# A change to a kernel

A Trainium2 kernel in raw Bass. Each change is traced through the code before it is run; then its result is given, and at the end why.

## The inputs

The reference program's inputs, by name, type and shape:

~~~text
x: float32 [8, 128, 256]
ctx_2048: float32 [8, 128, 256]
L0_xattn_ln1_w: float32 [256]
L0_xattn_ln1_b: float32 [256]
L0_xattn_ln2_w: float32 [256]
L0_xattn_ln2_b: float32 [256]
L0_xattn_maa_x: float32 [256]
L0_xattn_maa_w1: float32 [256, 160]
L0_xattn_maa_w2: float32 [5, 32, 256]
L0_xattn_maa_stack: float32 [5, 256]
L0_xattn_time_decay: float32 [256]
L0_xattn_decay_w1: float32 [256, 64]
L0_xattn_decay_w2: float32 [64, 256]
L0_xattn_faaaa: float32 [32, 8]
L0_xattn_Wr: float32 [256, 256]
L0_xattn_Wk: float32 [256, 256]
L0_xattn_Wv: float32 [256, 256]
L0_xattn_Wg: float32 [256, 256]
L0_xattn_Wo: float32 [256, 256]
L0_xattn_gn_w: float32 [256]
L0_xattn_gn_b: float32 [256]
L0_xattn_ffn_maa_k: float32 [256]
L0_xattn_ffn_maa_r: float32 [256]
L0_xattn_ffn_Wk: float32 [256, 256]
L0_xattn_ffn_Wr: float32 [256, 256]
L0_xattn_ffn_Wv: float32 [256, 256]
L1_xattn_Wqkv0: float32 [3072, 128]
L1_xattn_Wqkv1: float32 [3072, 128]
L1_xattn_Winj0: float32 [3072, 128]
L1_xattn_Winj1: float32 [3072, 128]
L1_xattn_Wo: float32 [128, 1024]
L1_xattn_bo: float32 [128]
L1_xattn_r_w_bias: float32 [16, 64]
~~~

## The kernel

This version passes the check below. Parts that the changes do not touch are left out, as marked.

~~~python
from contextlib import ExitStack
import concourse.bass as bass
from concourse import mybir
F32 = mybir.dt.float32
F32R = mybir.dt.float32r
ALU = mybir.AluOpType
ACT = mybir.ActivationFunctionType
AX = mybir.AxisListType
P = 128
B = 8
T = 128
E = 256
ET = E // P
SD = 8
HT = P // SD
H0 = E // SD
MIX = 5
XM = 32
XD = 64
EPS = 1e-5
NH = 16
DH = 64
NP = NH // 2
HD = NH * DH
SCALE = DH ** -0.5
MIX_ORDER = [1, 0, 2, 3, 4]
SLOT_W, SLOT_K, SLOT_V, SLOT_R, SLOT_G = range(MIX)
MIX_USES = [("mix0", [0, 1]), ("mix1", [2, 3]), ("mix2", [4])]
CONSTS = [("ln1_w", ET), ("ln1_b", ET), ("ln2_w", ET), ("ln2_b", ET), ("maa_x", ET), ("maa", MIX * ET),
# ... lines 30 to 35 left out
NCONST = _n
L0W = ["Wk", "Wr", "Wv", "Wg", "Wo", "fWk", "fWr", "fWv"]
SCHEDULE = {
# ... lines 39 to 47 left out
ORDER = [name for p in range(NP) for phase in ("start", "a", "b", "c")
         for name in SCHEDULE.get((p, phase), [])]
L1_STAGES = ["split", "V00", "V01", "V10", "V11", "Y'", "YT'", "OT'"]
NO_SCRATCH = ["split", "ln1", "xhat", "scan0", "scan1", "scan2", "scan3", "hrstd", "xhat2"]
STEP_USES = [name for name in ORDER if name not in NO_SCRATCH]
L0_USES = [name for name in STEP_USES if name not in L1_STAGES]
SECTIONS = {
# ... lines 55 to 60 left out
LOOP_STEPS = B - 2
START_STEPS = 5
SETUP_STEPS = START_STEPS + 8
def scratch_plan():
    plan, total, of_bank = {}, 0, [0, 0]
    for section, uses in SECTIONS.items():
# ... lines 67 to 76 left out
def rwkv_then_attention(nc, x, ctx_in, consts, state0, l0w, maa_w1, maa_w2, decay_w1, decay_w2,
                        wqkv, winj, wo1, out):
    plan = scratch_plan()
    with ExitStack() as stack:
        def sb(name, shape, dt=F32):
            return stack.enter_context(nc.sbuf_tensor(name, shape, dt))
        def psum(name, shape, dt=F32):
            return stack.enter_context(nc.psum_tensor(name, shape, dt))
        def sem(name):
            return stack.enter_context(nc.semaphore(name))
# ... lines 87 to 152 left out
        v_hi = sb("v_hi", [P, ET, NP, 3 * DH], F32R)
        v_lo = sb("v_lo", [P, ET, NP, 3 * DH], F32R)
        nmax = sb("nmax", [P, 2, 2, ET])
        prob = sb("prob", [P, 2, 2, ET, E])
        probT_hi = sb("probT_hi", [P, 2, 2, ET, E], F32R)
        probT_lo = sb("probT_lo", [P, 2, 2, ET, E], F32R)
        wv_in = [prob[:, :, :, :, :].rearrange("p a h i j -> p a (h i j)"),
                 vrep[:, :, :, :].rearrange("p n d x -> p (n d x)")]
        rden = sb("rden", [P, E])
        attnT = sb("attnT", [P, NP, E])
        y_sb = sb("y_sb", [P, E])
        yn = y_sb[:, :].rearrange("p (t n) -> p t n", t=ET)
        st3 = sb("st3", [P, ET, 6])
        mv3 = sb("mv3", [P, ET, 2])
        ve3 = sb("ve3", [P, ET])
        rstd3 = sb("rstd3", [P, ET])
        o_sb = sb("o_sb", [P, E])
        qk_ps = psum("qk_ps", [P, 2, E])
        s_ps = [psum(f"s_ps{h}", [P, ET, E]) for h in range(2)]
        t_ps = [psum(f"t_ps{h}", [P, ET, E]) for h in range(2)]
        o_ps = psum("o_ps", [P, 2, E])
        scr = [psum(f"scr{n}", [P, 512]) for n in range(2)]
        x_in, u_loaded, out_stored = sem("x_in"), sem("u_loaded"), sem("out_stored")
        in_cst, in_mix, in_l0a, in_l0b, in_l1a, in_wv0, in_wv1, in_wo1 = (sem(f"in_{n}") for n in ("cst", "mix", "l0a", "l0b", "l1a", "wv0", "wv1", "wo1"))
        setup = sem("setup")
        w2a_zeroed = sem("w2a_zeroed")
        wv_hi_s, wv_lo_s = sem("wv_hi_s"), sem("wv_lo_s")
        scr_ready = sem("scr_ready")
# ... lines 181 to 197 left out
        qk_hi_s = sem("qk_hi_s")
        qk_s = sem("qk_s")
        zu_hi_s, zu_lo_s = sem("zu_hi_s"), sem("zu_lo_s")
        score_s = sem("score_s")
        max_s = sem("max_s")
        prob_s = sem("prob_s")
        turn_s = sem("turn_s")
        probT_hi_s, probT_s = sem("probT_hi_s"), sem("probT_s")
        pv_s = sem("pv_s")
        rden_s = sem("rden_s")
        attn_s = sem("attn_s")
        y_s = sem("y_s")
        stats3, mean3, eps3, rstd3_s, yn_s = (sem(n) for n in ("stats3", "mean3", "eps3", "rstd3_s", "yn_s"))
        block = stack.enter_context(nc.Block())
        def col(name, n=0):
            return cst[:, COL[name] + n:COL[name] + n + 1]
        def l0_weight(name):
            return l0w_sb[:, L0W.index(name), :, :]
        def use(section, name, b):
            bank, before, bank_before, step, bank_step = plan[section, name]
            if section != "loop":
                return bank, before + 1, bank_before
            return bank, b * step + (before + 1 - step), b * bank_step + (bank_before - bank_step)
        def included(section, name):
            if name in L1_STAGES:
                return section in ("loop", "last") or (section == "first" and not name.endswith("'")) or (
                    section == "tail" and name.endswith("'"))
            return section in ("prologue", "first", "loop")
        def stages(section, slot, phase):
            return [name for name in SCHEDULE.get((slot, phase), []) if included(section, name)]
        def pair_values(v, oh, lt):
            return v[:, lt, 4 * oh:4 * oh + 4, :].rearrange("p n (b d) -> p n b d", b=3)[:, :, 0:3:2, :]
        def spread_v(n):
            t, dh = n // 2, n % 2
            src = v_sb[:, t * P:(t + 1) * P].rearrange("p (h d) -> p d h", d=SD)[:, dh * 4:dh * 4 + 4, :]
            dst = vrep[:, n, :, :].rearrange("p d (h k) -> p d h k", k=SD)
            return dst, src[:, :, :, None].to_broadcast([P, 4, HT, SD])
        def run_steps(eng, step, tail=None):
            step("first", 0)
            with eng.Fori(1, B - 1) as b:
                step("loop", b)
            step("last", B - 1)
            if tail:
                tail()
        @block.sync
        def _(sp):
            sp.dma_start(x_sb[:, :], x[0]).then_inc(x_in, 16)
            sp.dma_start(cst[:, :], consts).then_inc(in_cst, 16)
            sp.dma_start(w1_sb[:, :, :], maa_w1).then_inc(in_mix, 16)
            sp.wait_ge(w2a_zeroed, 1)
            for m in range(4):
                rows = slice(m * XM, (m + 1) * XM)
                sp.dma_start(w2a_sb[rows, m, :], maa_w2[rows, :]).then_inc(in_mix, 16)
            sp.dma_start(w2b_sb[:, :], maa_w2[4 * XM:5 * XM, :]).then_inc(in_mix, 16)
            sp.dma_start(dw1_sb[:, :, :], decay_w1).then_inc(in_l0a, 16)
            sp.dma_start(dw2_sb[:, :], decay_w2).then_inc(in_l0a, 16)
            sp.dma_start(s0_all[:, :, :, :], state0).then_inc(in_cst, 16)
            sp.dma_start(l0w_sb[:, 0:4, :, :], l0w[:, 0:4]).then_inc(in_l0a, 16)
            sp.dma_start(l0w_sb[:, 4:8, :, :], l0w[:, 4:8]).then_inc(in_l0b, 16)
            sp.dma_start(u_in[:, :], ctx_in[0]).then_inc(u_loaded, 16)
            for n, w in enumerate((wqkv, winj)):
                sp.dma_start(wqk_sb[:, n, :, :], w[:, :, 0:2 * HD]).then_inc(in_l1a, 16)
            sp.dma_start(wo1_sb[:, :, :], wo1).then_inc(in_wo1, 16)
            sp.dma_start(wv_in[0], wqkv[:, :, 2 * HD:3 * HD]).then_inc(in_wv0, 16)
            sp.wait_ge(scr_ready, use("prologue", "red", -1)[1])
            sp.dma_start(wv_in[1], winj[:, :, 2 * HD:3 * HD]).then_inc(in_wv1, 16)
            def load_next(section, b):
                bank, _, before = use(section, "wo", b - 1)
                sp.wait_ge(scr_free[bank], before + 1)
                sp.dma_start(x_sb[:, :], x[b + 1]).then_inc(x_in, 16)
                sp.wait_ge(u_s, b + 1)
                sp.dma_start(u_in[:, :], ctx_in[b + 1]).then_inc(u_loaded, 16)
            def store(section, b):
                bank, _, before = use(section, "OT'", b + 1)
                sp.wait_ge(scr_free[bank], before + 1)
                sp.dma_start(out[b], o_sb[:, :]).then_inc(out_stored, 16)
            load_next("prologue", 0)
            load_next("first", 1)
            with sp.Fori(1, B - 2) as b:
                store("loop", b - 1)
                load_next("loop", b + 1)
            store("loop", B - 3)
            store("last", B - 2)
            store("tail", B - 1)
            sp.wait_ge(out_stored, 16 * B)
        @block.gpsimd
        def _(pool):
            done = 0
            def chained(ins):
                nonlocal done
                done += 1
                ins.then_inc(setup, 1)
                pool.wait_ge(setup, done)
            def copy(dst, src, shape):
                ones = one[:, :]
                while len(ones.shape) < len(shape):
                    ones = ones[:, None]
                return pool.tensor_tensor(dst, src, ones.to_broadcast(shape), ALU.mult)
            def rsqrt(var, ve, rstd, n, wait_var, eps_sem, rstd_sem, val):
                pool.wait_ge(wait_var, val)
                pool.tensor_tensor(ve, var, eps_row[:, 0:n], ALU.add).then_inc(eps_sem, 1)
                pool.wait_ge(eps_sem, val)
                pool.tensor_tensor(rstd, ve, minus_half[:, 0:n], ALU.pow).then_inc(rstd_sem, 1)
            def shifted_rows(c):
                n = COL["prev"]
                prev = cst[:, n:n + 2 * B * ET].rearrange("p (r b t) -> p r b t", r=2, b=B)
                pool.tensor_copy(xn[:, :, 0:1], prev[:, 0, bass.ds(c, 1), :].rearrange("p b t -> p t b")).then_inc(prev1_s, 1)
            def shifted_row2(c):
                n = COL["prev"]
                prev = cst[:, n:n + 2 * B * ET].rearrange("p (r b t) -> p r b t", r=2, b=B)
                pool.tensor_copy(xn2[:, :, 0:1], prev[:, 1, bass.ds(c, 1), :].rearrange("p b t -> p t b")).then_inc(prev2_s, 1)
            def first_states(c):
                pool.tensor_copy(states[:, :, :, 0:1],
                                 s0_all[:, bass.ds(c, 1), :, :].rearrange("p b t d -> p t d b")).then_inc(s0_s, 1)
            def mix_add(section, c, n):
                name, slots = MIX_USES[n]
                bank, _, before = use(section, name, c - 1)
                pool.wait_ge(scr_free[bank], before + 1)
                a, z = slots[0], slots[-1] + 1
                xb = xn[:, None, :, 1:T + 1].to_broadcast([P, z - a, ET, T])
                pool.tensor_tensor(x5[:, a:z, :, :], x5[:, a:z, :, :], xb, ALU.add).then_inc(x5_s, 1)
            def spread(c):
                pool.wait_ge(v_s, c + 1)
                for n in range(2, 4):
                    dst, src = spread_v(n)
                    last = copy(dst, src, [P, 4, HT, SD]) if n == 2 else pool.tensor_copy(dst, src)
                    last.then_inc(vrep_s[n], 1)
            def receive(c, n):
                t, dh = n // 2, n % 2
                d = slice(dh * 4, dh * 4 + 4)
                pool.wait_ge(scan_s, 4 * c + n + 1)
                r = kr_sb[:, 1, t:t + 1, :].to_broadcast([P, 4, T])
                pool.tensor_tensor(kv[:, n, :, :], states[:, t, d, 0:T], r, ALU.mult).then_inc(rs_s, 1)
            def stage(section, b, name):
                c = b + 1
                if name == "ln1":
                    rsqrt(mv1[:, 1:2], ve1[:, :], rstd1[:, :], 1, mean1, eps1, rstd1_s, c + 1)
                    shifted_rows(c)
                if name in ("mix0", "mix1", "mix2"):
                    mix_add(section, c, int(name[3]))
                if name == "vg":
                    first_states(c)
                    shifted_row2(c)
                    spread(c)
                if name in ("scan0", "scan1", "scan2", "scan3"):
                    receive(c, int(name[4]))
                if name == "red":
                    pool.wait_ge(gn_s, 7 * c + 7)
                    pool.tensor_tensor(hrstd[:, :], hve[:, :], minus_half[:, :], ALU.pow).then_inc(hrstd_s, 1)
                if name == "wo":
                    rsqrt(mv2[:, 1:2], ve2[:, :], rstd2[:, :], 1, mean2, eps2, rstd2_s, c + 1)
                if name == "split":
                    pool.wait_ge(zu_hi_s, b + 1)
                    for n, src in enumerate((z_sb, u_sb)):
                        last = pool.tensor_tensor(zu_lo[:, n, :], src[:, :], zu_hi[:, n, :], ALU.subtract)
                    last.then_inc(zu_lo_s, 1)
                if name == "YT'":
                    rsqrt(mv3[:, :, 1], ve3[:, :], rstd3[:, :], ET, mean3, eps3, rstd3_s, b)
            def keep_z(section, b):
                if section != "first":
                    pool.wait_ge(y_s, b)
                pool.wait_ge(z_s, b + 1)
                pool.tensor_tensor(zres[:, :], z_sb[:, :], col("bo").to_broadcast([P, E]), ALU.add).then_inc(zres_s, 1)
            def take_u(b):
                pool.wait_ge(proj_s, NP * b)
                pool.wait_ge(u_loaded, 16 * (b + 1))
                copy(u_sb[:, :], u_in[:, :], [P, E]).then_inc(u_s, 1)
            def step(section, b):
                if included(section, "ln1"):
                    stage(section, b, "ln1")
                for p in range(NP):
                    for phase in "abc":
                        for name in stages(section, p, phase):
                            stage(section, b, name)
                    if p == 4:
                        keep_z(section, b)
                    if p == 6 and section != "last":
                        take_u(b + 1)
            chained(pool.memset(carrier[:, :], 0.0))
            chained(pool.memset(minus_half[:, :], -0.5))
            chained(pool.memset(eps_row[:, :], EPS))
# ... lines 379 to 386 left out
                                       base=0, pattern=[[-SD, HT]], channel_multiplier=1))
            chained(pool.affine_select(out=head_ones[:, :], in_=head_ones[:, :], compare_op=ALU.is_ge, fill=0.0,
                                       base=SD - 1, pattern=[[SD, HT]], channel_multiplier=-1))
            chained(pool.memset(select[:, :, :], 0.0))
            chained(pool.tensor_copy(select[:, :, SD], head_ones[:, :]))
            chained(pool.memset(one[:, :], 1.0))
            chained(pool.memset(v_hi[:, :, :, DH:2 * DH].bitcast(F32), 1.0))
            chained(pool.memset(v_lo[:, :, :, DH:2 * DH].bitcast(F32), 0.0))
            for name in ORDER[1:]:
                if included("prologue", name):
                    stage("prologue", -1, name)
                if name == "mix2":
                    pool.wait_ge(u_loaded, 16)
                    pool.tensor_copy(u_sb[:, :], u_in[:, :]).then_inc(u_s, 1)
            pool.wait_ge(wv_lo_s, 2)
            run_steps(pool, step, lambda: stage("tail", B, "YT'"))
        @block.scalar
        def _(act):
            def l0_scratch(section, c, name):
                bank, ready, _ = use(section, name, c - 1)
                act.wait_ge(scr_ready, ready)
                return scr[bank], scr_free[bank]
            def mix_tanh(section, c):
                ps, free = l0_scratch(section, c, "mixin")
                act.activation(xxx[:, :], ps[:, 0:T], ACT.Tanh)
                act.activation(xxx4[:, :], ps[0:XM, T:2 * T], ACT.Tanh).then_inc(free, 1)
            def decay_tanh(section, c):
                ps, free = l0_scratch(section, c, "dec1")
                act.activation(dtanh, ps[0:XD, 0:T], ACT.Tanh).then_inc(free, 1)
            def decay_exp(section, c):
                ps, free = l0_scratch(section, c, "dec2")
                for t in range(ET):
                    last = act.activation(w_sb[:, t, :], ps[:, t * T:(t + 1) * T], ACT.Exp, bias=col("decay", t))
                last.then_inc(free, 1)
                _, _, before = use(section, "dec2", c - 1)
                act.wait_ge(free, before + 1)
                act.activation(w_sb[:, :, :], w_sb[:, :, :], ACT.Exp, scale=-1.0).then_inc(w_s, 1)
            def key_receptance(section, c):
                ps, free = l0_scratch(section, c, "kr")
                act.activation(kr_sb[:, :, :, :], ps[:, :].rearrange("p (a t n) -> p a t n", a=2, t=ET),
                               ACT.Copy).then_inc(free, 1)
            def value_gate(section, c):
                ps, free = l0_scratch(section, c, "vg")
                g = ps[:, E:2 * E].rearrange("p (t n) -> p t n", t=ET)
                act.activation(v_sb[:, :], ps[:, 0:E], ACT.Copy).then_inc(v_s, 1)
                act.activation(g_sb[:, :, :], g, ACT.Copy)
                act.activation(gate[:, :, :], g, ACT.Tanh, scale=0.5).then_inc(free, 1)
                act.wait_ge(v_s, c + 1)
                for n in range(2):
                    dst, src = spread_v(n)
                    act.activation(dst, src, ACT.Copy).then_inc(vrep_s[n], 1)
            def norm_affine(section, c):
                ps, free = l0_scratch(section, c, "attT")
                for t in range(ET):
                    last = act.activation(yT[:, t, :], ps[:, t * T:(t + 1) * T], ACT.Identity,
                                          scale=col("gn_w", t), bias=col("gn_b", t))
                last.then_inc(free, 1)
            def ffn_act(section, c):
                ps, free = l0_scratch(section, c, "kkrr")
                act.activation(krelu[:, :, :], ps[:, 0:E].rearrange("p (t n) -> p t n", t=ET),
                               ACT.Relu)
                act.activation(rtanh[:, :], ps[:, E:2 * E], ACT.Tanh, scale=0.5).then_inc(free, 1)
            def qk_out(g, p):
                par = p % 2
                act.wait_ge(proj_s, NP * g + p + 1)
                act.activation(q_hi[:, par, :], qk_ps[:, 0, :], ACT.Identity, bias=col("q_bias", p))
                act.activation(k_hi[:, par, :], qk_ps[:, 1, :], ACT.Copy, scale=SCALE).then_inc(qk_hi_s, 1)
            def exps(g, p, h):
                par = p % 2
                act.wait_ge(max_s, 16 * g + 2 * p + h + 1)
                for it in range(ET):
                    last = act.activation(prob[:, par, h, it, :], s_ps[h][:, it, :], ACT.Exp,
                                          bias=nmax[:, par, h, it:it + 1])
                last.then_inc(prob_s, 1)
            def turned(b, p):
                for h in range(2):
                    act.wait_ge(turn_s, 16 * b + (2 * p + h + 1))
                    act.activation(probT_hi[:, p % 2, h, :, :], t_ps[h][:, :, :], ACT.Copy).then_inc(probT_hi_s, 1)
            def by_pair(ps):
                return ps[:, :].rearrange("p (n h d) -> p n h d", n=4, h=2)
            def values(section, b, name):
                bank, ready, _ = use(section, name, b)
                act.wait_ge(scr_ready, ready)
                oh, lt = int(name[1]), int(name[2])
                act.activation(pair_values(v_hi, oh, lt), by_pair(scr[bank]), ACT.Copy).then_inc(v_hi_s, 1)
            def stage(section, b, name):
                parts = {"mixin": mix_tanh, "dec1": decay_tanh, "dec2": decay_exp, "kr": key_receptance,
                         "vg": value_gate, "attT": norm_affine, "kkrr": ffn_act}
                if name in parts:
                    parts[name](section, b + 1)
                if name.startswith("V"):
                    values(section, b, name)
                if name == "split":
                    act.wait_ge(z_s, b + 1)
                    act.activation(zu_hi[:, 0, :], z_sb[:, :], ACT.Copy)
                    act.wait_ge(u_s, b + 1)
                    act.activation(zu_hi[:, 1, :], u_sb[:, :], ACT.Copy).then_inc(zu_hi_s, 1)
            def step(section, b):
                if section != "first":
                    turned(b - 1, NP - 1)
                qk_out(b, 0)
                for p in range(NP):
                    exps(b, p, 0)
                    exps(b, p, 1)
                    for name in stages(section, p, "a"):
                        stage(section, b, name)
                    if p < NP - 1:
                        qk_out(b, p + 1)
                    if p > 0:
                        turned(b, p - 1)
                    for name in stages(section, p, "b") + stages(section, p, "c"):
                        stage(section, b, name)
            act.wait_ge(in_cst, 32)
            for name in ORDER:
                if included("prologue", name):
                    stage("prologue", -1, name)
                if name == "vg":
                    act.wait_ge(in_wv0, 16)
                    act.activation(wv_hi[:, 0, :, :], wv_in[0], ACT.Copy).then_inc(wv_hi_s, 1)
                if name == "attT":
                    act.wait_ge(in_wv1, 16)
                    act.activation(wv_hi[:, 1, :, :], wv_in[1], ACT.Copy).then_inc(wv_hi_s, 1)
            act.wait_ge(wv_lo_s, 2)
            run_steps(act, step, lambda: turned(B - 1, NP - 1))
        @block.vector
        def _(dve):
            def wait_apart(s, val):
                dve.wait_ge(s, val)
                dve.tensor_copy(carrier[:, 1:2], carrier[:, 0:1])
            def scratch(section, b, name):
                bank, ready, _ = use(section, name, b)
                dve.wait_ge(scr_ready, ready)
                return scr[bank], scr_free[bank]
            def layer_stats(src, wait, val, st, mv, st_sem, mv_sem, n):
                dve.wait_ge(wait, val)
                dve.bn_stats(st, src).then_inc(st_sem, 1)
                wait_apart(st_sem, n)
                dve.bn_aggr(mv, st).then_inc(mv_sem, 1)
            def normalise(dst, src, mv, rstd, wait, n, ready):
                dve.wait_ge(wait, n)
                dve.tensor_scalar(dst, src, mv[:, 0:1], rstd[:, 0:1], ALU.subtract, ALU.mult).then_inc(ready, 1)
            def shift_in(section, c, name, dst, ln, prev, diff, diff_sem):
                ps, free = scratch(section, c - 1, name)
# ... lines 530 to 533 left out
                dve.wait_ge(prev, c + 1)
                dve.wait_ge(free, use(section, name, c - 1)[2] + 1)
                dve.tensor_tensor(diff[:, :, :], dst[:, :, 0:T], dst[:, :, 1:T + 1], ALU.subtract).then_inc(diff_sem, 1)
                dve.wait_ge(diff_sem, c + 1)
            def mix_in(c):
                for t in range(ET):
                    last = dve.scalar_tensor_tensor(xin[:, t, :], sx[:, t, :], col("maa_x", t), xn[:, t, 1:T + 1],
                                                    ALU.mult, ALU.add)
                last.then_inc(xin_s, 1)
# ... lines 543 to 551 left out
            def bonus_rk(section, c):
                bank, _, before = use(section, "kr", c - 1)
                dve.wait_ge(scr_free[bank], before + 1)
                for t in range(ET):
                    last = dve.scalar_tensor_tensor(bonus[:, t, :], kr_sb[:, 1, t, :], col("bonus", t),
                                                    kr_sb[:, 0, t, :], ALU.mult, ALU.mult)
                last.then_inc(bonus_s, 1)
            def make_gate(section, c):
                bank, _, before = use(section, "vg", c - 1)
                dve.wait_ge(scr_free[bank], before + 1)
                dve.scalar_tensor_tensor(gate[:, :, :], gate[:, :, :], 1.0, g_sb[:, :, :],
                                         ALU.add, ALU.mult).then_inc(gate_s, 1)
            def key_value(section, c, n):
                t, dh = n // 2, n % 2
                ps, free = scratch(section, c - 1, f"vr{n}")
                k = kr_sb[:, 0, t:t + 1, :].to_broadcast([P, 4, T])
                dve.tensor_tensor(kv[:, n, :, :], ps[:, :].rearrange("p (d n) -> p d n", d=4), k,
                                  ALU.mult).then_inc(free, 1)
            def scans(section, c, n):
                t, dh = n // 2, n % 2
# ... lines 572 to 580 left out
            def group_norm(section, c):
# ... lines 582 to 591 left out
                dve.wait_ge(gn_s, n + 3)
                dve.tensor_tensor(bonus_v[:, :], xhat[:, :], xhat[:, :], ALU.mult).then_inc(gn_s, 1)
                dve.wait_ge(gn_s, n + 4)
                dve.tensor_reduce(hsq[:, :], heads(bonus_v[:, :]), AX.X, ALU.add).then_inc(gn_s, 1)
                dve.wait_ge(gn_s, n + 5)
                dve.tensor_scalar(hve[:, :], hsq[:, :], 1.0 / SD, EPS, ALU.mult, ALU.add).then_inc(gn_s, 2)
            def heads(a):
                return a.rearrange("p (h d) -> p h d", d=SD)
            def spread(a):
                return a.rearrange("p (h o) -> p h o", o=1).to_broadcast([P, H0, SD])
            def group_normed(c):
                dve.wait_ge(hrstd_s, c + 1)
                dve.tensor_tensor(heads(att[:, :]), heads(xhat[:, :]), spread(hrstd[:, :]), ALU.mult).then_inc(yhat_s, 1)
            def gated(section, c):
                bank, _, before = use(section, "attT", c - 1)
                dve.wait_ge(scr_free[bank], before + 1)
                dve.scalar_tensor_tensor(ygT, gate[:, :, :], 0.5, yT, ALU.mult,
                                         ALU.mult).then_inc(ygT_s, 1)
            def residual1(section, c):
                ps, free = scratch(section, c - 1, "wo")
                dve.tensor_tensor(x1[:, :], ps[:, 0:E], x_sb[:, :], ALU.add).then_inc(free, 1)
                layer_stats(x1[:, :], free, use(section, "wo", c - 1)[2] + 1, st2[:, :], mv2[:, :], stats2, mean2, c + 1)
            def residual1_normed(c):
                normalise(xhat[:, :], x1[:, :], mv2, rstd2, rstd2_s, c + 1, xhat2_s)
            def ffn_in(section, c):
                shift_in(section, c, "x2T", xn2, "ln2", prev2_s, sx2, sx2_s)
                for dst, name in ((xk, "ffn_k"), (xr, "ffn_r")):
                    for t in range(ET):
                        last = dve.scalar_tensor_tensor(dst[:, t, :], sx2[:, t, :], col(name, t),
                                                        xn2[:, t, 1:T + 1], ALU.mult, ALU.add)
                last.then_inc(xkr_s, 1)
            def ffn_mid(section, c):
                bank, _, before = use(section, "kkrr", c - 1)
                dve.wait_ge(scr_free[bank], before + 1)
                dve.tensor_tensor(krelu[:, :, :], krelu[:, :, :], krelu[:, :, :], ALU.mult).then_inc(ksq_s, 1)
                dve.tensor_scalar(rtanh[:, :], rtanh[:, :], 0.5, 0.5, ALU.mult, ALU.add).then_inc(rsig_s, 1)
            def make_z(section, c):
                ps, free = scratch(section, c - 1, "ffn")
                dve.wait_ge(rsig_s, c + 1)
                dve.tensor_tensor(rtanh[:, :], ps[:, 0:E], rtanh[:, :], ALU.mult).then_inc(free, 1)
                dve.wait_ge(free, use(section, "ffn", c - 1)[2] + 1)
                if section != "prologue":
                    dve.wait_ge(proj_s, NP * c)
                    dve.wait_ge(zres_s, c)
                dve.tensor_tensor(z_sb[:, :], rtanh[:, :], x1[:, :], ALU.add).then_inc(z_s, 1)
            def qk_out(g, p):
                par = p % 2
                dve.wait_ge(qk_hi_s, NP * g + p + 1)
                dve.scalar_tensor_tensor(q_lo[:, par, :], qk_ps[:, 0, :], col("q_bias", p), q_hi[:, par, :], ALU.add,
                                         ALU.subtract)
                dve.scalar_tensor_tensor(k_lo[:, par, :], qk_ps[:, 1, :], SCALE, k_hi[:, par, :], ALU.mult,
                                         ALU.subtract).then_inc(qk_s, 1)
            def maxes(b, p, h):
                dve.wait_ge(score_s, 16 * b + 2 * p + h + 1)
                dve.tensor_reduce(nmax[:, p % 2, h, :], s_ps[h][:, :, :], AX.X, ALU.max, negate=True).then_inc(max_s, 1)
            def turned(b, p):
                for h in range(2):
                    dve.wait_ge(probT_hi_s, 16 * b + (2 * p + h + 1))
                    dve.tensor_tensor(probT_lo[:, p % 2, h, :, :], t_ps[h][:, :, :], probT_hi[:, p % 2, h, :, :],
                                      ALU.subtract).then_inc(probT_s, 1)
            def attended(section, b, p):
                dve.wait_ge(pv_s, NP * b + (p + 1))
                for h in range(2):
                    mine, other = slice(h * DH, (h + 1) * DH), slice((1 - h) * DH, (2 - h) * DH)
                    last = dve.reciprocal(rden[mine, :], o_ps[other, h, :])
                last.then_inc(rden_s, 1)
                dve.wait_ge(rden_s, NP * b + (p + 1))
                if p == 0 and section != "first":
                    dve.wait_ge(scr_ready, use(section, "Y'", b)[1])
                for h in range(2):
                    mine = slice(h * DH, (h + 1) * DH)
                    last = dve.tensor_tensor(attnT[mine, p, :], o_ps[mine, h, :], rden[mine, :], ALU.mult)
                last.then_inc(attn_s, 1)
            def values(section, b, name):
                bank, _, _ = use(section, name, b)
                oh, lt = int(name[1]), int(name[2])
                dve.wait_ge(v_hi_s, 4 * b + (2 * oh + lt + 1))
                ps = scr[bank][:, :].rearrange("p (n h d) -> p n h d", n=4, h=2)
                dve.tensor_tensor(pair_values(v_lo, oh, lt), ps, pair_values(v_hi, oh, lt),
                                  ALU.subtract).then_inc(scr_free[bank], 1)
            def add_z(section, b):
                ps, free = scratch(section, b, "Y'")
                dve.wait_ge(zres_s, b)
                dve.tensor_tensor(y_sb[:, :], ps[:, 0:E], zres[:, :], ALU.add).then_inc(free, 1)
                dve.wait_ge(free, use(section, "Y'", b)[2] + 1)
                dve.tensor_copy(carrier[:, 1:2], carrier[:, 0:1]).then_inc(y_s, 1)
            def finish(section, b):
                ps, free = scratch(section, b, "YT'")
                y = ps[:, 0:E].rearrange("p (t n) -> p t n", t=ET)
                for t in range(ET):
                    last = dve.bn_stats(st3[:, t, :], y[:, t, :])
                    last.then_inc(stats3, 1)
                wait_apart(stats3, 2 * b)
                for t in range(ET):
                    last = dve.bn_aggr(mv3[:, t, :], st3[:, t, :])
                last.then_inc(mean3, 1)
            def finish_normed(section, b):
                bank, _, before = use(section, "YT'", b)
                y = scr[bank][:, 0:E].rearrange("p (t n) -> p t n", t=ET)
                dve.wait_ge(rstd3_s, b)
                for t in range(ET):
                    last = dve.tensor_scalar(yn[:, t, :], y[:, t, :], mv3[:, t, 0:1], rstd3[:, t:t + 1],
                                             ALU.subtract, ALU.mult)
                    last.then_inc(scr_free[bank] if t else yn_s, 1)
            def store_out(section, b):
                ps, free = scratch(section, b, "OT'")
                if section == "tail":
                    dve.wait_ge(out_stored, 16 * (b - 1))
                dve.tensor_copy(o_sb[:, :], ps[:, 0:E]).then_inc(free, 1)
            def stage(section, b, name):
                c = b + 1
                if name == "ln1":
                    layer_stats(x_sb[:, :], x_in, 16 * (c + 1), st1[:, :], mv1[:, :], stats1, mean1, c + 1)
                if name == "xhat":
                    normalise(xhat[:, :], x_sb[:, :], mv1, rstd1, rstd1_s, c + 1, xhat_s)
                if name == "xT":
                    shift_in(section, c, "xT", xn, "ln1", prev1_s, sx, sx_s)
                    mix_in(c)
                if name in ("mix0", "mix1", "mix2"):
                    mixes(section, c, int(name[3]))
                if name == "vg":
                    bonus_rk(section, c)
                    make_gate(section, c)
                if name in ("vr0", "vr1", "vr2", "vr3"):
                    key_value(section, c, int(name[2]))
                if name in ("scan0", "scan1", "scan2", "scan3"):
                    scans(section, c, int(name[4]))
                if name == "red":
                    group_norm(section, c)
                if name == "hrstd":
                    group_normed(c)
                if name == "attT":
                    gated(section, c)
                if name == "wo":
                    residual1(section, c)
                if name == "xhat2":
                    residual1_normed(c)
                if name == "x2T":
                    ffn_in(section, c)
                if name == "kkrr":
                    ffn_mid(section, c)
                if name == "ffn":
                    make_z(section, c)
                if name.startswith("V"):
                    values(section, b, name)
                if name == "Y'":
                    add_z(section, b)
                if name == "YT'":
                    finish(section, b)
                    finish_normed(section, b)
                if name == "OT'":
                    store_out(section, b)
            def step(section, b):
                if included(section, "ln1"):
                    stage(section, b, "ln1")
                if section != "first":
                    turned(b - 1, NP - 1)
                    attended(section, b - 1, NP - 2)
                if included(section, "xhat"):
                    stage(section, b, "xhat")
                qk_out(b, 0)
                if included(section, "xT"):
                    stage(section, b, "xT")
                if section != "first":
                    attended(section, b - 1, NP - 1)
                for p in range(NP):
                    maxes(b, p, 0)
                    maxes(b, p, 1)
                    for name in stages(section, p, "a"):
                        stage(section, b, name)
                    if p < NP - 1:
                        qk_out(b, p + 1)
                    if p > 0:
                        turned(b, p - 1)
                    for name in stages(section, p, "b"):
                        stage(section, b, name)
                    if p > 1:
                        attended(section, b, p - 2)
                    for name in stages(section, p, "c"):
                        stage(section, b, name)
                if section == "loop":
                    dve.wait_ge(out_stored, 16 * b)
            def tail():
                turned(B - 1, NP - 1)
                attended("tail", B - 1, NP - 2)
                attended("tail", B - 1, NP - 1)
                add_z("tail", B)
                finish("tail", B)
                finish_normed("tail", B)
                store_out("tail", B)
            dve.memset(w2a_sb[:, :, :], 0.0).then_inc(w2a_zeroed, 1)
            dve.wait_ge(in_cst, 32)
# ... lines 784 to 793 left out
        def _(pe):
            def read(section, b, name):
                bank, _, before = use(section, name, b)
                pe.wait_ge(scr_free[bank], before + 1)
            def scratch(section, b, name):
                bank, _, before = use(section, name, b)
                if section != "prologue" or before > 0:
                    pe.wait_ge(scr_free[bank], before)
                return scr[bank]
            def tokens_first(ps, weight, src, col0=0):
                for t in range(ET):
                    last = pe.matmul(ps[:, col0:col0 + E], src[:, t, :], weight[:, t, :], start=(t == 0), stop=(t == ET - 1))
                return last
            def channels_first(ps, weight, src, col0=0):
                for f in range(ET):
                    for t in range(ET):
                        last = pe.matmul(ps[:, col0 + f * T:col0 + (f + 1) * T], weight[:, t, f * P:(f + 1) * P],
                                         src[:, t, :], start=(t == 0), stop=(t == ET - 1))
                return last
            def turn(ps, src):
                for t in range(ET):
                    last = pe.transpose(ps[:, t * T:(t + 1) * T], src[:, t * P:(t + 1) * P], ident[:, :])
                return last
            def l0_use(section, c, name):
# ... lines 818 to 892 left out
                else:
                    assert name == "ffn", name
                    pe.wait_ge(ksq_s, c + 1)
                    last = tokens_first(scratch(section, b, name), l0_weight("fWv"), krelu)
                last.then_inc(scr_ready, 1)
            def project(b, p):
                n = NP * b + p
# ... lines 900 to 911 left out
            def values(section, b, name):
                oh, lt = int(name[1]), int(name[2])
                if name == "V00":
                    pe.wait_ge(zu_lo_s, b + 1)
                    if section == "first":
                        pe.wait_ge(wv_lo_s, 2)
                ps = scratch(section, b, name)
                o = slice(oh * (HD // 2), (oh + 1) * (HD // 2))
                terms = [(n, x, w) for n in range(2) for x, w in ((zu_hi, wv_hi), (zu_hi, wv_lo), (zu_lo, wv_hi))]
                for i, (n, x, w) in enumerate(terms):
                    last = pe.matmul(ps[:, :], x[:, n, lt * P:(lt + 1) * P], w[:, n, lt, o], start=(i == 0),
                                     stop=(i == len(terms) - 1))
                last.then_inc(scr_ready, 1)
            def scores(section, b, p):
                pe.wait_ge(qk_s, NP * b + (p + 1))
                for h in range(2):
                    if p > 0 or section != "first":
                        pe.wait_ge(prob_s, 16 * b + (2 * p + h - 1))
                    rows = slice(h * DH, (h + 1) * DH)
                    for it in range(ET):
                        for i, (q, k) in enumerate(((q_hi, k_hi), (q_hi, k_lo), (q_lo, k_hi))):
                            last = pe.matmul(s_ps[h][:, it, :], q[rows, p % 2, it * P:(it + 1) * P], k[rows, p % 2, :],
                                             start=(i == 0), stop=(i == 2))
                    last.then_inc(score_s, 1)
            def turn_probs(first, b, p):
                for h in range(2):
                    pe.wait_ge(prob_s, 16 * b + (2 * p + h + 1))
                    if not first:
                        pe.wait_ge(probT_s, 16 * b + (2 * p + h - 1))
                    for it in range(ET):
                        for jt in range(ET):
                            last = pe.transpose(t_ps[h][:, jt, it * P:(it + 1) * P], prob[:, p % 2, h, it, jt * P:(jt + 1) * P],
                                                ident[:, :])
                    last.then_inc(turn_s, 1)
            def attend(first, b, p):
                if not first:
                    pe.wait_ge(attn_s, NP * b + p)
                for h in range(2):
                    pe.wait_ge(probT_s, 16 * b + (2 * p + h + 1))
                    terms = [(jt, v, pr) for jt in range(ET)
                             for v, pr in ((v_hi, probT_hi), (v_lo, probT_hi), (v_hi, probT_lo))]
                    for i, (jt, v, pr) in enumerate(terms):
                        last = pe.matmul(o_ps[:, h, :], v[:, jt, p, h * DH:(h + 2) * DH], pr[:, p % 2, h, jt, :],
                                         start=(i == 0), stop=(i == len(terms) - 1))
                last.then_inc(pv_s, 1)
            def output(section, b):
                pe.wait_ge(attn_s, NP * b)
                ps = scratch(section, b, "Y'")
                for p in range(NP):
                    last = pe.matmul(ps[:, 0:E], wo1_sb[:, p, :], attnT[:, p, :], start=(p == 0), stop=(p == NP - 1))
                last.then_inc(scr_ready, 1)
            def output_to_rows(section, b):
                pe.wait_ge(y_s, b)
                turn(scratch(section, b, "YT'"), y_sb).then_inc(scr_ready, 1)
            def output_turned(section, b):
                read(section, b, "YT'")
                ps = scratch(section, b, "OT'")
                for t in range(ET):
                    last = pe.transpose(ps[:, t * P:(t + 1) * P], yn[:, t, :], ident[:, :])
                last.then_inc(scr_ready, 1)
            def stage(section, b, name):
                if name in NO_SCRATCH:
                    return
                if name.startswith("V"):
                    values(section, b, name)
                elif name == "Y'":
                    output(section, b)
                elif name == "YT'":
                    output_to_rows(section, b)
                elif name == "OT'":
                    output_turned(section, b)
                else:
                    l0_use(section, b + 1, name)
            def step(section, b):
                if section != "first":
                    turn_probs(False, b - 1, NP - 1)
                    attend(False, b - 1, NP - 2)
                project(b, 0)
                if included(section, "xT"):
                    stage(section, b, "xT")
                if section != "first":
                    attend(False, b - 1, NP - 1)
                for p in range(NP):
                    scores(section, b, p)
                    for name in stages(section, p, "a"):
                        stage(section, b, name)
                    if p < NP - 1:
                        project(b, p + 1)
                    if p > 0:
                        turn_probs(section == "first" and p == 1, b, p - 1)
                    for name in stages(section, p, "b"):
                        stage(section, b, name)
                    if p > 1:
                        attend_values(section, b, p - 2)
                        attend(section == "first" and p == 2, b, p - 2)
                    for name in stages(section, p, "c"):
                        stage(section, b, name)
            def attend_values(section, b, p):
                if p in (0, 4):
                    read(section, b, f"V{p // 4}0")
                    read(section, b, f"V{p // 4}1")
            def tail():
                turn_probs(False, B - 1, NP - 1)
                attend(False, B - 1, NP - 2)
                attend(False, B - 1, NP - 1)
                output("tail", B)
                output_to_rows("tail", B)
                output_turned("tail", B)
# ... lines 1020 to 1034 left out
def kernel(**inputs):
# ... lines 1036 to 1041 left out
    def tiles(v):
        v = v.reshape(-1, ET, P)
        return np.moveaxis(v, 2, 0).reshape(P, -1)
    def rows(w):
        return np.moveaxis(w.reshape(ET, P, -1), 1, 0)
# ... lines 1047 to 1073 left out
    args = [nc.dram_tensor(k, v.shape, mybir.dt.from_np(v.dtype), kind="ExternalInput").ap() for k, v in arrays.items()]
    args.append(nc.dram_tensor("out_z", (B, T, E), F32, kind="ExternalOutput").ap())
# ... lines 1076 to 1079 left out
~~~

## The check

Each version is built for the chip and then run in the instruction-level simulator with its race detector on. The run must end, and the outputs must be finite and agree with the reference within bounds. A version can fail by a data race, a semaphore race, a deadlock, NaN or inf, wrong values, a read of memory that it has not written, or a refusal by the build. The simulator fills memory that was never written with NaN and refuses most reads of bytes that still belong to an earlier tile. The race detector takes semaphore waits and drains, with what follows from them, as order. Queue order serves between TensorE's matmuls and transposes, except in the row-tile case below; on another engine it does not order a compute instruction's write after an earlier compute instruction's read, whatever the distance. It also counts as data races, when nothing orders them, two engines on one PSUM bank and 32-partition quadrant, reads included; two matmuls from different row tiles of one tiling mode into one bank and quadrant; and two Pool instructions in which different Q7 cores both read or both write the same 16 partitions, the cores being counted from each operand's start partition. A wait on an engine's compute instruction covers its earlier compute instructions. Most reads of SBUF or PSUM bytes last written under another tensor's name are refused, padding included.

## Change 1, to the kernel above

~~~diff
--- before.py
+++ after.py
@@ -158,7 +158,8 @@
         probT_lo = sb("probT_lo", [P, 2, 2, ET, E], F32R)
         wv_in = [prob[:, :, :, :, :].rearrange("p a h i j -> p a (h i j)"),
                  vrep[:, :, :, :].rearrange("p n d x -> p (n d x)")]
-        rden = sb("rden", [P, E])
+        prob_sum = sb("prob_sum", [P, 2, 2, ET])
+        rden = sb("rden", [P, 2, 2, ET])
         attnT = sb("attnT", [P, NP, E])
         y_sb = sb("y_sb", [P, E])
         yn = y_sb[:, :].rearrange("p (t n) -> p t n", t=ET)
@@ -170,7 +171,7 @@
         qk_ps = psum("qk_ps", [P, 2, E])
         s_ps = [psum(f"s_ps{h}", [P, ET, E]) for h in range(2)]
         t_ps = [psum(f"t_ps{h}", [P, ET, E]) for h in range(2)]
-        o_ps = psum("o_ps", [P, 2, E])
+        o_ps = psum("o_ps", [P, E])
         scr = [psum(f"scr{n}", [P, 512]) for n in range(2)]
         x_in, u_loaded, out_stored = sem("x_in"), sem("u_loaded"), sem("out_stored")
         in_cst, in_mix, in_l0a, in_l0b, in_l1a, in_wv0, in_wv1, in_wo1 = (sem(f"in_{n}") for n in ("cst", "mix", "l0a", "l0b", "l1a", "wv0", "wv1", "wo1"))
@@ -201,6 +202,7 @@
         score_s = sem("score_s")
         max_s = sem("max_s")
         prob_s = sem("prob_s")
+        norm_s = sem("norm_s")
         turn_s = sem("turn_s")
         probT_hi_s, probT_s = sem("probT_hi_s"), sem("probT_s")
         pv_s = sem("pv_s")
@@ -353,6 +355,12 @@
                     last.then_inc(zu_lo_s, 1)
                 if name == "YT'":
                     rsqrt(mv3[:, :, 1], ve3[:, :], rstd3[:, :], ET, mean3, eps3, rstd3_s, b)
+            def normalise(b, p):
+                pool.wait_ge(rden_s, NP * b + (p + 1))
+                for h in range(2):
+                    x = prob[:, p % 2, h, :, :]
+                    r = rden[:, p % 2, h, :].rearrange("p (i o) -> p i o", o=1).to_broadcast([P, ET, E])
+                    pool.tensor_tensor(x, x, r, ALU.mult).then_inc(norm_s, 1)
             def keep_z(section, b):
                 if section != "first":
                     pool.wait_ge(y_s, b)
@@ -369,6 +377,8 @@
                     for phase in "abc":
                         for name in stages(section, p, phase):
                             stage(section, b, name)
+                        if phase == "a":
+                            normalise(b, p)
                     if p == 4:
                         keep_z(section, b)
                     if p == 6 and section != "last":
@@ -390,7 +400,7 @@
             chained(pool.memset(select[:, :, :], 0.0))
             chained(pool.tensor_copy(select[:, :, SD], head_ones[:, :]))
             chained(pool.memset(one[:, :], 1.0))
-            chained(pool.memset(v_hi[:, :, :, DH:2 * DH].bitcast(F32), 1.0))
+            chained(pool.memset(v_hi[:, :, :, DH:2 * DH].bitcast(F32), 0.0))
             chained(pool.memset(v_lo[:, :, :, DH:2 * DH].bitcast(F32), 0.0))
             for name in ORDER[1:]:
                 if included("prologue", name):
@@ -456,12 +466,17 @@
                 act.wait_ge(max_s, 16 * g + 2 * p + h + 1)
                 for it in range(ET):
                     last = act.activation(prob[:, par, h, it, :], s_ps[h][:, it, :], ACT.Exp,
-                                          bias=nmax[:, par, h, it:it + 1])
+                                          bias=nmax[:, par, h, it:it + 1], accum_out=prob_sum[:, par, h, it:it + 1])
                 last.then_inc(prob_s, 1)
             def turned(b, p):
                 for h in range(2):
                     act.wait_ge(turn_s, 16 * b + (2 * p + h + 1))
                     act.activation(probT_hi[:, p % 2, h, :, :], t_ps[h][:, :, :], ACT.Copy).then_inc(probT_hi_s, 1)
+            def attended(section, b, p):
+                act.wait_ge(pv_s, NP * b + (p + 1))
+                if p == 0 and section != "first":
+                    act.wait_ge(scr_ready, use(section, "Y'", b)[1])
+                act.activation(attnT[:, p, :], o_ps[:, :], ACT.Copy).then_inc(attn_s, 1)
             def by_pair(ps):
                 return ps[:, :].rearrange("p (n h d) -> p n h d", n=4, h=2)
             def values(section, b, name):
@@ -484,7 +499,10 @@
             def step(section, b):
                 if section != "first":
                     turned(b - 1, NP - 1)
+                    attended(section, b - 1, NP - 2)
                 qk_out(b, 0)
+                if section != "first":
+                    attended(section, b - 1, NP - 1)
                 for p in range(NP):
                     exps(b, p, 0)
                     exps(b, p, 1)
@@ -494,7 +512,11 @@
                         qk_out(b, p + 1)
                     if p > 0:
                         turned(b, p - 1)
-                    for name in stages(section, p, "b") + stages(section, p, "c"):
+                    for name in stages(section, p, "b"):
+                        stage(section, b, name)
+                    if p > 1:
+                        attended(section, b, p - 2)
+                    for name in stages(section, p, "c"):
                         stage(section, b, name)
             act.wait_ge(in_cst, 32)
             for name in ORDER:
@@ -507,7 +529,11 @@
                     act.wait_ge(in_wv1, 16)
                     act.activation(wv_hi[:, 1, :, :], wv_in[1], ACT.Copy).then_inc(wv_hi_s, 1)
             act.wait_ge(wv_lo_s, 2)
-            run_steps(act, step, lambda: turned(B - 1, NP - 1))
+            def tail():
+                turned(B - 1, NP - 1)
+                attended("tail", B - 1, NP - 2)
+                attended("tail", B - 1, NP - 1)
+            run_steps(act, step, tail)
         @block.vector
         def _(dve):
             def wait_apart(s, val):
@@ -649,19 +675,9 @@
                     dve.wait_ge(probT_hi_s, 16 * b + (2 * p + h + 1))
                     dve.tensor_tensor(probT_lo[:, p % 2, h, :, :], t_ps[h][:, :, :], probT_hi[:, p % 2, h, :, :],
                                       ALU.subtract).then_inc(probT_s, 1)
-            def attended(section, b, p):
-                dve.wait_ge(pv_s, NP * b + (p + 1))
-                for h in range(2):
-                    mine, other = slice(h * DH, (h + 1) * DH), slice((1 - h) * DH, (2 - h) * DH)
-                    last = dve.reciprocal(rden[mine, :], o_ps[other, h, :])
-                last.then_inc(rden_s, 1)
-                dve.wait_ge(rden_s, NP * b + (p + 1))
-                if p == 0 and section != "first":
-                    dve.wait_ge(scr_ready, use(section, "Y'", b)[1])
-                for h in range(2):
-                    mine = slice(h * DH, (h + 1) * DH)
-                    last = dve.tensor_tensor(attnT[mine, p, :], o_ps[mine, h, :], rden[mine, :], ALU.mult)
-                last.then_inc(attn_s, 1)
+            def sums(b, p):
+                dve.wait_ge(prob_s, 16 * b + (2 * p + 2))
+                dve.reciprocal(rden[:, p % 2, :, :], prob_sum[:, p % 2, :, :]).then_inc(rden_s, 1)
             def values(section, b, name):
                 bank, _, _ = use(section, name, b)
                 oh, lt = int(name[1]), int(name[2])
@@ -746,14 +762,11 @@
                     stage(section, b, "ln1")
                 if section != "first":
                     turned(b - 1, NP - 1)
-                    attended(section, b - 1, NP - 2)
                 if included(section, "xhat"):
                     stage(section, b, "xhat")
                 qk_out(b, 0)
                 if included(section, "xT"):
                     stage(section, b, "xT")
-                if section != "first":
-                    attended(section, b - 1, NP - 1)
                 for p in range(NP):
                     maxes(b, p, 0)
                     maxes(b, p, 1)
@@ -761,20 +774,17 @@
                         stage(section, b, name)
                     if p < NP - 1:
                         qk_out(b, p + 1)
+                    sums(b, p)
                     if p > 0:
                         turned(b, p - 1)
                     for name in stages(section, p, "b"):
                         stage(section, b, name)
-                    if p > 1:
-                        attended(section, b, p - 2)
                     for name in stages(section, p, "c"):
                         stage(section, b, name)
                 if section == "loop":
                     dve.wait_ge(out_stored, 16 * b)
             def tail():
                 turned(B - 1, NP - 1)
-                attended("tail", B - 1, NP - 2)
-                attended("tail", B - 1, NP - 1)
                 add_z("tail", B)
                 finish("tail", B)
                 finish_normed("tail", B)
@@ -935,7 +945,7 @@
                     last.then_inc(score_s, 1)
             def turn_probs(first, b, p):
                 for h in range(2):
-                    pe.wait_ge(prob_s, 16 * b + (2 * p + h + 1))
+                    pe.wait_ge(norm_s, 16 * b + (2 * p + h + 1))
                     if not first:
                         pe.wait_ge(probT_s, 16 * b + (2 * p + h - 1))
                     for it in range(ET):
@@ -946,13 +956,12 @@
             def attend(first, b, p):
                 if not first:
                     pe.wait_ge(attn_s, NP * b + p)
-                for h in range(2):
-                    pe.wait_ge(probT_s, 16 * b + (2 * p + h + 1))
-                    terms = [(jt, v, pr) for jt in range(ET)
-                             for v, pr in ((v_hi, probT_hi), (v_lo, probT_hi), (v_hi, probT_lo))]
-                    for i, (jt, v, pr) in enumerate(terms):
-                        last = pe.matmul(o_ps[:, h, :], v[:, jt, p, h * DH:(h + 2) * DH], pr[:, p % 2, h, jt, :],
-                                         start=(i == 0), stop=(i == len(terms) - 1))
+                pe.wait_ge(probT_s, 16 * b + (2 * p + 2))
+                terms = [(h, jt, v, pr) for h in range(2) for jt in range(ET)
+                         for v, pr in ((v_hi, probT_hi), (v_lo, probT_hi), (v_hi, probT_lo))]
+                for i, (h, jt, v, pr) in enumerate(terms):
+                    last = pe.matmul(o_ps[:, :], v[:, jt, p, h * DH:(h + 2) * DH], pr[:, p % 2, h, jt, :],
+                                     start=(i == 0), stop=(i == len(terms) - 1))
                 last.then_inc(pv_s, 1)
             def output(section, b):
                 pe.wait_ge(attn_s, NP * b)
~~~

### Trace

1. Diff, hunk by hunk.
 - SBUF: new `prob_sum` [P,2,2,ET]; `rden` goes from [P,E] to [P,2,2,ET].
 - PSUM: `o_ps` goes from [P,2,E] (2 KiB) to [P,E] (1 KiB).
 - New semaphore `norm_s`.
 - Pool: new `normalise(b, p)`, which scales `prob` in place by `rden`; called after phase a of every slot.
 - Pool setup: the middle block of `v_hi` is set to 0.0 instead of 1.0.
 - ACT: `exps` gains `accum_out`; new `attended` copies `o_ps` to `attnT`; calls added at step start, in slots p > 1 and in the tail.
 - DVE: `attended` removed with its waits on `pv_s`, `rden_s` and Y' `scr_ready`; `sums` added before `turned(b, p - 1)`.
 - PE: `turn_probs` waits on `norm_s`; `attend` becomes one 12-matmul group over both heads.

2. Is the new product right? `pair_values` fills blocks 0 and 2 of the three 64-column blocks; block 1 is memset to 0.0 in both `v_hi` and `v_lo`, over all ET and NP. For h=0, `h * DH:(h + 2) * DH` is columns 0..127: head 0 values, then zeros. For h=1 it is 64..191: zeros, then head 1 values. Output partitions 0..63 therefore collect head 0 plus zero, and 64..127 zero plus head 1. The terms number 2*2*3 = 12, with `start` at i=0 and `stop` at i=11. The bits cleared at i=0 are set by that same 128-partition, 256-column write, so the later 11 add. Both heads can share `o_ps`.

3. Is the normalisation along the right axis? `prob[:, par, h, it, :]` has queries on partitions and tile `it`, keys on the free axis. `accum_out` sums over keys into one [P,1] cell per (par, h, it). The Trainium skill says the accumulator output adds the fp32 results along the free dimension. `rden` cell (par, h, i) is broadcast over E keys in `normalise`, so each row is divided by its own sum. `probT_hi` and `probT_lo` are then taken from normalised values, and copying `o_ps` gives the final attention. The row maximum contributes exp(0)=1, so no reciprocal is of zero.

4. Order within one pair, b=0 p=0. ACT's two exps calls bring `prob_s` to 2; `sums` waits for 16*0+2=2, then sets `rden_s` to 1; `normalise` waits for 1 and raises `norm_s` to 1, then 2; `turn_probs` waits for 1, then 2. At b=3 p=5: `prob_s` 48+12=60, `rden_s` 30, `norm_s` 59 and 60. At b=7 p=7: 128, 64, 127 and 128. DVE raises `rden_s` 8 times per step and Pool raises `norm_s` 16 times, so the counts match. Each has a single incrementing engine.

5. Can `exps(p)` overwrite `prob` or `prob_sum` while pair p-2 is in use? `exps(p)` waits `max_s`, which follows `score_s` of p. PE issues `scores(b, p)` after `turn_probs(p-2)` in slot p-1, and that turn waited for `norm_s` of p-2. The PE completion covers its transposes, and `norm_s` covers Pool's in-place writes. `sums(p-2)` precedes `maxes(p)` on DVE, so `max_s` covers its read. Across a step, `turn_probs(False, b - 1, 7)` still precedes slot 0. Ordered.

6. Can `sums(p)` overwrite `rden` while Pool reads pair p-2? `sums(p)` waits `prob_s` of p, which descends through `max_s` and `score_s` from the PE turn that waited for `norm_s` of p-2. Both Pool reads are done.

7. The removed DVE `pv_s` waits: did they protect `probT_lo`? `turned(p)` on DVE waits `probT_hi_s`, from ACT, which waited `turn_s` of p. PE issues `turn_probs(p)` in slot p+1, after `attend(p-2)` in slot p. The Trainium skill states that matmuls start and complete in program order, so `turn_s` covers that attend. The same chain protects `probT_hi`. For `v_hi` and `v_lo`, all attends of step b-1 are issued before slot 0 of step b, so `scr_ready` of V00 covers them.

8. `o_ps` and `attnT` on ACT. PE's `attend(p)` waits `attn_s` >= NP*b+p, raised by ACT's read of the previous pair; no engine other than PE and ACT touches that tensor. At p=0 beyond the first step ACT waits the Y' ready value before overwriting `attnT`, as the removed code did; pairs 1..7 follow that wait on ACT. `output` waits `attn_s` NP*b, that is, all eight pairs. Those accesses are ordered too.

9. Deadlock in a slot? Pool's `normalise(p)` sits behind its phase-a stages; those wait on ACT and DVE work of the same phase, ahead of `sums(p)` on DVE. DVE's `qk_out(b, p + 1)` needs ACT and PE work that sits before `turn_probs(p-1)`. `turn_probs(p-1)` needs `normalise(p-1)`, one slot back. ACT's `attended(p-2)` waits a PE attend placed at the same point between b and c. That attend needs `turned(p-2)` from slot p-1 and `attended(p-3)` from ACT's slot p-1. No cycle appears in these. The waits inside `project` are left out.

10. Step start and end. PE attend of pair 6 needs `attended` of pair 5, done in ACT's slot 7. ACT then does `attended` 6, `qk_out(b, 0)`, `attended` 7; PE runs attend 6, project 0, the xT stage, attend 7. The xT stage hangs on DVE's xhat, which waits `rstd1_s` from Pool's ln1, reached after `normalise(b-1, 7)`. DVE issued that pair's `sums` in the previous step. No loop back to ACT's later work. The tail has ACT running turned 7, attended 6, 7, matching PE. The Y' wait at p=0 could block ACT if PE reached Y' late; `SCHEDULE` is left out, and the printed lines give no later ACT work that Y' needs.

11. Legality. Pool's operands (`prob`, `rden`) are SBUF; the PSUM read moved to ACT, which may read PSUM. All new operands start at partition 0. `reciprocal` has matching [P,2,ET] shapes. SBUF shrinks.

12. Does the smaller `o_ps` shift `scr`? Every other PSUM tensor shown is 2 KiB. If raw allocation packed bytes, `scr[0]` would begin half a bank in and a 512-column matmul would straddle two banks. The Trainium skill says one matmul targets one bank, but does not say how this allocator places tensors. Nothing printed shows packing, so this stays a residual risk.

13. Weighing: no printed line yields a race, cycle or wrong number. The riskiest new access is Pool's in-place write of `prob`, closed by `pe.wait_ge(norm_s, 16 * b + (2 * p + h + 1))` and the score chain behind it. The main remaining doubt is PSUM placement. The forecast is a pass.

Verdict before the run: it passes the check (chance of passing: 77 in 100).

### Result

The version passed the check.

## Why change 1 passed

A near version failed with a data race:

~~~text
PsumBankConflict: PSUM bank conflict (core 0): PE WRITE(o_ps) and the earlier Activation READ(o_ps) both use PSUM bank 5, partitions 0-31, and nothing orders them: the earlier instruction is Activation instruction #68 and engine PE is only synchronized with Activation instructions through #67.
Prior Instruction I-539 : ACT Activation wait:S[pv_s]>=2 out=[dt.float32@attnT_set+256:[[2048, 128], [1, 256]]] in=[dt.float32@o_ps_set+256:[[512, 128], [1, 256]], 0, 1, 0] func=ActivationFunctionType.Copy  update:S[attn_s]++1
[cut]
~~~

From that version to this one (the hunks that bear on the fault; 3 others are left out):

~~~diff
--- before.py
+++ after.py
@@ -172,5 +172,5 @@
         s_ps = [psum(f"s_ps{h}", [P, ET, E]) for h in range(2)]
         t_ps = [psum(f"t_ps{h}", [P, ET, E]) for h in range(2)]
-        o_ps = psum("o_ps", [P, 2, E])
+        o_ps = psum("o_ps", [P, E])
         scr = [psum(f"scr{n}", [P, 512]) for n in range(2)]
         x_in, u_loaded, out_stored = sem("x_in"), sem("u_loaded"), sem("out_stored")
@@ -477,5 +477,5 @@
                 if p == 0 and section != "first":
                     act.wait_ge(scr_ready, use(section, "Y'", b)[1])
-                act.activation(attnT[:, p, :], o_ps[:, p % 2, :], ACT.Copy).then_inc(attn_s, 1)
+                act.activation(attnT[:, p, :], o_ps[:, :], ACT.Copy).then_inc(attn_s, 1)
             def by_pair(ps):
                 return ps[:, :].rearrange("p (n h d) -> p n h d", n=4, h=2)
@@ -956,10 +956,10 @@
             def attend(first, b, p):
                 if not first:
-                    pe.wait_ge(attn_s, NP * b + (p - 1))
+                    pe.wait_ge(attn_s, NP * b + p)
                 pe.wait_ge(probT_s, 16 * b + (2 * p + 2))
                 terms = [(h, jt, v, pr) for h in range(2) for jt in range(ET)
                          for v, pr in ((v_hi, probT_hi), (v_lo, probT_hi), (v_hi, probT_lo))]
                 for i, (h, jt, v, pr) in enumerate(terms):
-                    last = pe.matmul(o_ps[:, p % 2, :], v[:, jt, p, h * DH:(h + 2) * DH], pr[:, p % 2, h, jt, :],
+                    last = pe.matmul(o_ps[:, :], v[:, jt, p, h * DH:(h + 2) * DH], pr[:, p % 2, h, jt, :],
                                      start=(i == 0), stop=(i == len(terms) - 1))
                 last.then_inc(pv_s, 1)
@@ -1013,5 +1013,5 @@
                     if p > 1:
                         attend_values(section, b, p - 2)
-                        attend(section == "first" and p < 4, b, p - 2)
+                        attend(section == "first" and p == 2, b, p - 2)
                     for name in stages(section, p, "c"):
                         stage(section, b, name)
~~~

The place most easily broken is the single-bank `o_ps`, now written by PE and read by ACT instead of DVE. Every pair's 12 matmuls target the same `o_ps[:, :]`, so the write of pair p must follow ACT's copy of pair p-1. `pe.wait_ge(attn_s, NP * b + p)` does that: ACT raises `attn_s` once per copy, so the value NP*b+p means that pairs 0..p-1 of step b have been read. For b=0, p=2 it asks for 2, the copy of pair 1.

The near version alternated halves, `o_ps[:, p % 2, :]`, and waited only for `NP * b + (p - 1)`. At p=2 that is 1, so pair 1's copy could still be running. Its message shows that copy: it waits `pv_s` >= 2 and reads `o_ps_set+256`, the second half, while PE writes `o_ps`; the PE instruction itself is cut, likely `attend` of pair 2. The bytes differ, but [P, 2, E] in fp32 is 2 KiB, one bank, and the message names bank 5, partitions 0-31. The deciding rule is in the message, the check and the Trainium skill's PSUM page: two engines on one bank and quadrant must be ordered, whatever the columns.

The trace in hindsight. The forecast was right. Step 8 decided it: PE's `attn_s` wait of NP*b+p against ACT's one increment per pair. Steps 4 and 5 close the other new hazard, the in-place `prob` write; recounted, 60, 30 and 59/60 at b=3, p=5 hold.

Step 10's "attend of pair 6 needs `attended` of pair 5, done in ACT's slot 7" is true: `attend` waits for `attn_s` of NP*b+6, and ACT's slot 7 holds `attended` of pair 5. Its "No loop back" rests partly on the unprinted `SCHEDULE`, so there the support is incomplete. Step 9 left out `project`.

The pass settles, for the simulator, step 12's placement doubt and step 10's Y' doubt; a chip run is not run.

To carry over. When a change moves a PSUM read to another engine or splits a buffer into halves, check whether the halves share a bank and quadrant, and count the writer's wait against the last read of that bank, not of those columns.
